# A change to a kernel

A Trainium2 kernel in raw Bass. Each change is traced through the code before it is run; then its result is given, and at the end why.

## The reference

~~~python
import numpy as np
import jax
import jax.numpy as jnp
def _softmax(x, axis=-1):
    return jax.nn.softmax(x, axis=axis)
def _gelu(x):
    return jax.nn.gelu(x, approximate=True)
def _silu(x):
    return jax.nn.silu(x)
def _sigmoid(x):
    return jax.nn.sigmoid(x)
def _layernorm(x, axis=-1, eps=1e-05):
    m = jnp.mean(x, axis=axis, keepdims=True)
    v = jnp.var(x, axis=axis, keepdims=True)
    return (x - m) / jnp.sqrt(v + eps)
def _scatter_add(tgt, idx, src, axis=0):
    return tgt.at[idx].add(src)
def _segment_sum(src, seg, n):
    return jax.ops.segment_sum(src, seg, n)
kernel_name = 'mk_conv_preact_d2_conv_nhwc512_r4_dd1042'
def setup_inputs(seed: int=0):
    np.random.seed(seed)
    _w = jnp.asarray
    def _rec_inputs():
        import jax
        import jax.numpy as jnp
        _gk = jax.random.key(seed)
        x = -0.0002091 + 1 * jax.random.normal(jax.random.fold_in(_gk, 1), (16, 28, 28, 128), jnp.float32)
        return x
    x = _rec_inputs()
    def _L0_conv_setup():
        import jax, jax.numpy as jnp
        import numpy as np
        from jax import lax
        NUM_GROUPS = 32
        key = jax.random.key(seed)
        kx, kw = jax.random.split(key)
        B, H, Wd, Cin = (16, 28, 28, 128)
        filters = 128
        x = jax.random.normal(kx, (B, H, Wd, Cin), dtype=jnp.float32)
        W = jax.random.normal(kw, (3, 3, Cin // NUM_GROUPS, filters), dtype=jnp.float32) * 0.05
        return {'x': x, 'W': W}
    _L0_conv_all = _L0_conv_setup()
    _L0_conv_in = {k: v for k, v in _L0_conv_all.items() if k in ('W',)}
    del _L0_conv_all
    def _L1_conv_setup():
        import jax, jax.numpy as jnp
        import numpy as np
        DIM = 128
        HEADS = 16
        HEAD_DIM = DIM // HEADS
        K = 7
        R = (K - 1) // 2
        SCALE = HEAD_DIM ** (-0.5)
        key = jax.random.key(seed)
        k0, k1, k2, k3 = jax.random.split(key, 4)
        x = jax.random.normal(k0, (8, 56, 56, DIM), jnp.float32)
        w_qkv = jax.random.normal(k1, (DIM, 3 * DIM), jnp.float32) * 0.02
        b_qkv = jnp.zeros((3 * DIM,), jnp.float32)
        rpb = jax.random.normal(k2, (HEADS, 2 * K - 1, 2 * K - 1), jnp.float32) * 0.02
        w_proj = jax.random.normal(k3, (DIM, DIM), jnp.float32) * 0.02
        b_proj = jnp.zeros((DIM,), jnp.float32)
        return {'x': x, 'w_qkv': w_qkv, 'b_qkv': b_qkv, 'rpb': rpb, 'w_proj': w_proj, 'b_proj': b_proj}
    _L1_conv_all = _L1_conv_setup()
    _L1_conv_in = {k: v for k, v in _L1_conv_all.items() if k in ('w_qkv', 'b_qkv', 'rpb', 'w_proj', 'b_proj')}
    del _L1_conv_all
    return {'x': x, 'L0_conv_W': _L0_conv_in['W'], 'L1_conv_w_qkv': _L1_conv_in['w_qkv'], 'L1_conv_b_qkv': _L1_conv_in['b_qkv'], 'L1_conv_rpb': _L1_conv_in['rpb'], 'L1_conv_w_proj': _L1_conv_in['w_proj'], 'L1_conv_b_proj': _L1_conv_in['b_proj']}
def reference(x, L0_conv_W, L1_conv_w_qkv, L1_conv_b_qkv, L1_conv_rpb, L1_conv_w_proj, L1_conv_b_proj):
    import jax
    import jax.numpy as jnp
    def _L0_conv_ref(x, W):
        import jax, jax.numpy as jnp
        import numpy as np
        from jax import lax
        NUM_GROUPS = 32
        return lax.conv_general_dilated(x, W, window_strides=(1, 1), padding='SAME', dimension_numbers=('NHWC', 'HWIO', 'NHWC'), feature_group_count=NUM_GROUPS)
    def _L1_conv_ref(x, w_qkv, b_qkv, rpb, w_proj, b_proj):
        import jax, jax.numpy as jnp
        import numpy as np
        DIM = 128
        HEADS = 16
        HEAD_DIM = DIM // HEADS
        K = 7
        R = (K - 1) // 2
        SCALE = HEAD_DIM ** (-0.5)
        B, H, W, C = x.shape
        qkv = (x @ w_qkv + b_qkv).reshape(B, H, W, 3, HEADS, HEAD_DIM)
        qkv = jnp.transpose(qkv, (3, 0, 4, 1, 2, 5))
        q, k, v = (qkv[0] * SCALE, qkv[1], qkv[2])
        start_h = jnp.clip(jnp.arange(H) - R, 0, H - K)
        start_w = jnp.clip(jnp.arange(W) - R, 0, W - K)
        qi_h = jnp.arange(H)
        qi_w = jnp.arange(W)
        logits = []
        for a in range(K):
            ih = start_h + a
            bh = ih + (K - 1) - qi_h
            for b in range(K):
                iw = start_w + b
                bw = iw + (K - 1) - qi_w
                ks = k[:, :, ih][:, :, :, iw]
                bias = rpb[:, bh][:, :, bw]
                logits.append(jnp.einsum('bnhwd,bnhwd->bnhw', q, ks) + bias[None])
        logits = jnp.stack(logits, axis=-1)
        attn = jax.nn.softmax(logits, axis=-1)
        out = jnp.zeros_like(q)
        i = 0
        for a in range(K):
            ih = start_h + a
            for b in range(K):
                iw = start_w + b
                vs = v[:, :, ih][:, :, :, iw]
                out = out + attn[..., i, None] * vs
                i += 1
        out = jnp.transpose(out, (0, 2, 3, 1, 4)).reshape(B, H, W, C)
        return out @ w_proj + b_proj
    def _gn(v, G=32, eps=1e-05):
        B_, H_, W_, C_ = v.shape
        g = v.reshape(B_, H_, W_, G, C_ // G)
        m = jnp.mean(g, axis=(1, 2, 4), keepdims=True)
        s = jnp.var(g, axis=(1, 2, 4), keepdims=True)
        return ((g - m) / jnp.sqrt(s + eps)).reshape(v.shape)
    def _ln_c(v, eps=1e-06):
        m = jnp.mean(v, axis=-1, keepdims=True)
        s = jnp.var(v, axis=-1, keepdims=True)
        return (v - m) / jnp.sqrt(s + eps)
    def _ln_t(v, eps=1e-05):
        m = jnp.mean(v, axis=-1, keepdims=True)
        s = jnp.var(v, axis=-1, keepdims=True)
        return (v - m) / jnp.sqrt(s + eps)
    def _to_tokens(v):
        B_, H_, W_, C_ = v.shape
        return v.reshape(B_, H_ * W_, C_)
    def _from_tokens(t, like):
        return t.reshape(like.shape)
    x = x + _L0_conv_ref(_gn(x), L0_conv_W)
    x = x + _L1_conv_ref(_gn(x), L1_conv_w_qkv, L1_conv_b_qkv, L1_conv_rpb, L1_conv_w_proj, L1_conv_b_proj)
    return x
_drawn_inputs = setup_inputs
def setup_inputs(seed=0):
    import zlib
    import numpy as np
    out = dict(_drawn_inputs(seed))
    spreads = {'L1_conv_b_qkv': (0.0, 0.416), 'L1_conv_b_proj': (0.0, 0.1)}
    factors = {'L1_conv_w_qkv': 8.0, 'L1_conv_rpb': 8.0, 'L1_conv_w_proj': 2.697}
    for name, (base, spread) in spreads.items():
        noise = np.random.default_rng([zlib.crc32(name.encode()), seed]).standard_normal(out[name].shape)
        drawn = base * np.exp(spread * noise) if base else spread * noise
        out[name] = jnp.asarray(drawn.astype(out[name].dtype))
    for name, factor in factors.items():
        out[name] = (out[name] * factor).astype(out[name].dtype)
    return out
~~~

## The kernel

This version passes the check below. Parts that the changes do not touch are left out, as marked.

~~~python
from contextlib import ExitStack
import concourse.bass as bass
from concourse import mybir
IMAGES, SIDE, CH = 16, 28, 128
POS = SIDE * SIDE
HEADS, HEAD_DIM = 16, 8
WIN, REACH = 7, 3
TABLE = 2 * WIN - 1
HALF = POS // 2
HALF_ROWS = SIDE // 2
NORM_GROUP = 4
PAD = SIDE + 2
PIECES, PIECE = 7, POS // 7
PATCH = 8
# ... lines 15 to 17 left out
PATCHES = OUTER_PATCHES + MIDDLE_PATCHES
CHUNK_Q = PATCH * PATCHES
TILES = 16
OUTER_W, MIDDLE_W, MIDDLE_COL = 16, 10, 9
# ... lines 22 to 25 left out
MIDDLE_FIRST, MIDDLE_ROWS = (0, 12), 19
CHUNK_KEYS = STRIP + 192
PAIRS = ((0, 1), (0, 0), (0, 2), (2, 0), (1, 1), (1, 0))
KEY_SLOTS = (slice(0, 3), slice(4, 6), slice(3, 4))
QUERY_SLOTS = (slice(1, 6, 2), slice(0, 5, 4), slice(2, 3))
HEAD_ROWS = len(PAIRS) * HEAD_DIM
PEAK_ROW = 2 * HEAD_ROWS
HEAD_PAIRS = HEADS // 2
WINDOWS = 14
GROUPS, GROUP_HEADS = 8, 2
GROUP_DIMS = GROUP_HEADS * HEAD_DIM
VALUE_COLS = GROUP_DIMS + GROUP_HEADS
X_RING = 4
# ... lines 39 to 41 left out
PATCH_KEYS = 80
# ... lines 43 to 89 left out
SEL_COLS = 24 * SEL_OUTER + 4 * SEL_MIDDLE
TABLE_SPLIT = 7
TABLE_PARTS = (TABLE_SPLIT * TABLE, (TABLE - TABLE_SPLIT) * TABLE)
# ... lines 93 to 98 left out
def selection_at(a, n, q, j):
    row, col = query_of(a, n, q, j)
    if n < ROWS_OF_PATCHES:
        first = 2 * outer_window(n) - 1
# ... lines 103 to 109 stand in the diff
    c = np.zeros((128, CONSTS), np.float32)
    window = np.zeros((128, BIAS_COLS // HEADS), np.float32)
    p = np.arange(128)
# ... lines 113 to 118 stand in the diff
        for n, at, count in bias_kinds(a):
            if n < ROWS_OF_PATCHES:
                krow, kcol = 2 * outer_window(n) - 1 + p // OUTER_W, OUTER_COL[a] + p % OUTER_W
            else:
                krow, kcol = middle_tile(a, n)[2] + p // MIDDLE_W, MIDDLE_COL + p % MIDDLE_W
            for q in range(PATCH):
                for j in range(count):
# ... lines 126 to 128 left out
                    window[:, at // HEADS + q * count + j] = np.where(seen, 0.0, NEG)
    sel = np.zeros((2, 128, SEL_COLS), np.float32)
    for dh in range(TABLE):
        for dw in range(TABLE):
            part, entry = (0, dh * TABLE + dw) if dh < TABLE_SPLIT else (1, (dh - TABLE_SPLIT) * TABLE + dw)
            for a in range(2):
                for c12 in range(12):
                    k = dw - (WIN - 1) + 16 * a + c12 - OUTER_COL[a]
                    if 0 <= k < OUTER_W:
                        sel[part, entry, (12 * a + c12) * SEL_OUTER + dh * OUTER_W + k] = 1
            for c4 in range(4):
                k = dw - (WIN - 1) + 12 + c4 - MIDDLE_COL
                if 0 <= k < MIDDLE_W:
                    sel[part, entry, 24 * SEL_OUTER + c4 * SEL_MIDDLE + (dh - SEL_MIDDLE_FIRST) * MIDDLE_W + k] = 1
    return c, window, (sel * BF16_ONE).astype(np.uint16)
def build(nc, x, conv_w, w_qkv, b_qkv, rpb, w_proj, b_proj, const, window, select, out):
    F32, BF16 = mybir.dt.float32, mybir.dt.bfloat16
    ALU, ACT, AX = mybir.AluOpType, mybir.ActivationFunctionType, mybir.AxisListType
    SCALE = float(HEAD_DIM) ** -0.5
    x_mid = nc.dram_tensor("x_mid", (IMAGES, CH, POS), F32, kind="Internal").ap()
    q_parts = nc.dram_tensor("q_parts", (2, 2, len(PAIRS), HEAD_DIM, 2, HEAD_PAIRS, CHUNK_Q), BF16, kind="Internal").ap()
    k_parts = nc.dram_tensor("k_parts", (2, 2, len(PAIRS), HEAD_DIM, 2, HEAD_PAIRS, CHUNK_KEYS), BF16, kind="Internal").ap()
    sums = nc.dram_tensor("sums", (2, 8, 2 * CHUNK_Q), F32, kind="Internal").ap()
    ctx = ExitStack()
    with ctx:
        CREDIT = {"weighted": 4, "scores": 1, "selected": 2,
# ... lines 155 to 161 stand in the diff
        bqkv = sb("bqkv", [128, 3])
        wproj = sb("wproj", [128, 2, CH])
        bproj = sb("bproj", [128, 1])
        scratch = sb("scratch", [128, 1])
        mvs = [sb(f"mv{i}", [128, IMAGES, 2]) for i in range(2)]
        smalls = [sb(f"small{i}", [128, 7, IMAGES]) for i in range(2)]
        credits = sb("credits", [128, len(CREDIT)])
        stats = sb("stats", [128, IMAGES, 12])
        wconv = sb("wconv", [128, 9, CH])
        padded = [sb(f"padded{i}", [128, PAD * PAD])[:, :] for i in range(2)]
        bias = sb("bias", [128, BIAS_COLS])
        biasp = sb("biasp", [128, 2, BIAS_PATCHES, PATCH_KEYS], BF16)
        S = sb("S", [128, 4, 512])
        VT = sb("VT", [128, 4, GROUPS, VALUE_COLS])
        mcol = sb("mcol", [128, PATCHES], BF16)
        masked = sb("masked", [128, 2, 128])
        halves = sb("halves", [128, 2, 128])
        packed = sb("packed", [128, PATCHES])
        den = sb("den", [128, 2 * CHUNK_Q])
        xa = sb("xa", [128, POS])
        xn = sb("xn", [128, POS])
        yo = sb("yo", [128, POS])
        late = sb("late", [128, 2 * CHUNK_Q + SEL_COLS // 2])
        SEL_RING = 3
        chosen = [sb("chosen0", [128, SEL_COLS], BF16)[:, :], late[:, 2 * CHUNK_Q:2 * CHUNK_Q + SEL_COLS // 2].bitcast(BF16)]
        sel = late[:, 0:2 * SEL_RING * CHUNK_Q].rearrange("p (c g q t) -> p c g q t", c=SEL_RING, g=2, q=PATCH)
        xr = late[:, 2 * SEL_RING * CHUNK_Q:2 * SEL_RING * CHUNK_Q + POS]
        area = [sb("area0", [128, IMAGES * POS]), sb("area1", [128, 13032])]
# ... lines 190 to 196 left out
        table = [sel[0:TABLE_PARTS[i], 0, i, 0, 0:HEADS] for i in range(2)]
# ... lines 198 to 200 left out
        KP, QP = HEAD_PAIRS * CHUNK_KEYS // 2, HEAD_PAIRS * CHUNK_Q
# ... lines 202 to 209 left out
        normed = part(1, 7520, 2 * CHUNK_Q)
        V = [part(1, 8512 + i * VALUES, VALUES) for i in range(2)]
        qf = part(1, 11072, POS)
        qparts = [part(1, 11856 + i * CHUNK_Q, CHUNK_Q, BF16) for i in range(3)]
        KINDS = [(a, n, at, count) for a in range(2) for n, at, count in bias_kinds(a)]
        def turned_bias(k):
            return PS[:, VALUE + k % 2, 0:64].bitcast(BF16)
        PS = ctx.enter_context(nc.psum_tensor("PS", [128, 8, 512], F32))
        SCORE, SUM, VALUE, PEAK, MISC = 0, 2, 4, 5, 6
        ROWS_IN = 16 * 3
        s = {name: ctx.enter_context(nc.semaphore("s_" + name)) for name in (
# ... lines 221 to 227 stand in the diff
            "var_sum", "sqrt_in", "sqrt_out", "padded_ready", "conv", "conv_added", "stats_in", "stats_out", "wconv_in")}
        def wait(eng, name, k):
            k += CREDIT.get(name, 0)
            assert k >= 0, (name, k)
            eng.wait_ge(s[name], k)
# ... lines 233 to 239 stand in the diff
        PROJECTED = {1: (Q, 0), 3: (Q, 1), 5: (VAL, 0), 7: (VAL, 1), 26: (KEY, 0), 28: (KEY, 1)}
        MISC_PROJECT, MISC_TURN = 13, 8
        SPREAD_FROM = 10
        SPREAD = ({10: (0, 1), 11: (2,), 12: (3,), 13: (4,), 14: (8, 9, 10), 15: (11, 12, 13), 0: (14, 15)},
# ... lines 244 to 252 left out
        STATS_BANK, TURN_BANK, LAST_STATS_BANK = SUM, SUM + 1, MISC + 1
# ... lines 254 to 262 left out
            return [k for k in range(2 * (h - PATCH_SLOT), 2 * (h - PATCH_SLOT) + 2) if 0 <= k < len(PATCH_SOURCES)]
        def chain_at(h, step):
            return [k for k, (_, _, at) in enumerate(CHAINS) if at is not None and at + step == h]
        def unit_bank(u):
            pair = PS[:, VALUE + 2 * (u % 2):VALUE + 2 * (u % 2) + 2, :]
# ... lines 268 to 274 stand in the diff
        LEAD = {5: ("q", 0), 30: ("k", 0), 31: ("k", 1)}
        SECOND = {5: ("k", 0), 7: ("k", 1), 9: ("q", 0)}
        REST = {0: ("k", 0), 1: ("k", 1), 2: ("k", 2), 3: ("k", 3), 4: ("q", 0), 5: ("q", 1)}
        THIRD = {6: ("k", 0), 7: ("k", 1), 8: ("k", 2), 9: ("k", 3), 10: ("q", 0), 11: ("q", 1)}
        def ahead(which):
            return 2 if which in (KEY, "k") else 1
        def misc_order():
            order = [("qkv", 0, which, half) for which in (KEY, Q, VAL) for half in range(2)]
            order += [("qkv", 1, KEY, half) for half in range(2)]
            for c in range(CHUNKS):
                for n in range(TILES):
                    step = n + TILES * (c % 2)
# ... lines 287 to 293 left out
            order += [("project", c) for c in (CHUNKS, CHUNKS + 1)]
# ... lines 295 to 297 left out
        def misc_project(c):
            return MISC_AT["project", c]
        def misc_qkv(i, which, half):
            return MISC_AT["qkv", i, which, half]
# ... lines 302 to 306 left out
        def next_tile(c, n, by):
            return divmod(TILES * c + n + by, TILES)
        def window_for_next(c, n):
            c, n = next_tile(c, n, 1)
            w = new_window(n)
            return None if w is None or c >= CHUNKS else (c, n, WINDOWS * c + w)
        def tiles_until(w):
            c, k = divmod(w, WINDOWS)
# ... lines 315 to 326 stand in the diff
                sp.wait_ge(s["xin_turned"], 2 * (i - X_RING + 1))
                sp.dma_start(xin[b], x[i].rearrange("(k p) c -> p k c", p=PIECE)).then_inc(s[f"xin_in{b}"], 16)
            def keep_middle(m):
                sp.wait_ge(s["conv_added"], 2 * m + 2)
                sp.dma_start(x_mid[m], X[:, m, :]).then_inc(s["x_mid_out"], 16)
                sp.wait_ge(s["x_mid_out"], 16 * (m + 1))
            def load_next(img):
                sp.dma_start(xa[:, :], x_mid[img]).then_inc(s["xa_in"], 16)
            def load_residual(img):
                sp.dma_start(xr[:, :], x_mid[img]).then_inc(s["xr_in"], 16)
# ... lines 337 to 358 left out
            def fill_keys(c):
                if c:
                    wait(sp, "scores", TILES * (c - 1))
# ... lines 362 to 371 left out
            def collect_denominators(c):
                to = sums[(c + 1) % 2]
                wait(sp, "summed", TILES * c)
                for g in range(4):
                    sp.dma_start(to[GROUP_HEADS * g:GROUP_HEADS * (g + 1), :],
                                 sel[32 * g + GROUP_DIMS:32 * g + VALUE_COLS, (c - 1) % SEL_RING, :, :, :].rearrange("p g q t -> p (g q t)")
                                 ).then_inc(s["sums_out"], 16)
            def pack_denominators(c):
                to = sums[(c + 1) % 2]
                wait(sp, "sums_out", 64 * (c + 1))
                sp.dma_start(packed[:, :], to.rearrange("h n -> (h n)").rearrange("(p n) -> p n", p=128)
                             ).then_inc(s["packed_in"], 16)
            def store_reciprocals(c):
                to = sums[(c + 1) % 2]
                wait(sp, "recip", c + 1)
                sp.dma_start(to.rearrange("h n -> (h n)").rearrange("(p n) -> p n", p=128), packed[:, :]
                             ).then_inc(s["recip_out"], 16)
            def spread_reciprocals(c):
                to = sums[(c + 1) % 2]
                wait(sp, "recip_out", 16 * (c + 1))
                wait(sp, "normed", c + 1)
                for g in range(4):
                    src = to[GROUP_HEADS * g:GROUP_HEADS * (g + 1), :].unsqueeze(1).broadcast_to([GROUP_HEADS, HEAD_DIM, 2 * CHUNK_Q])
                    sp.dma_start(den[32 * g:32 * g + GROUP_DIMS, :], src).then_inc(s["den_in"], 16)
            def store(i, img):
                wait(sp, "misc_out", misc_turn(i, 1) + 1)
                sp.dma_start(out[img].rearrange("(k p) c -> p k c", p=PIECE), ot[:, :, :]).then_inc(s["out_done"], 16)
            for i in range(X_RING, 2 * X_RING):
                load_image(i)
            for h in range(SLOTS):
# ... lines 402 to 407 left out
                if h == 18:
                    sp.wait_ge(s["xn_ready"], 1)
# ... lines 410 to 421 left out
            load_residual(IMAGES - 2)
            sp.wait_ge(s["xn_ready"], 2)
# ... lines 424 to 427 left out
            for c in range(CHUNKS):
                i, more = c // 2, c + 1 < CHUNKS
                if c % 2:
                    spread_reciprocals(c - 1)
# ... lines 432 to 434 left out
                    collect_denominators(c)
                    if more:
                        move_maxima(c + 1, 0)
                    pack_denominators(c)
# ... lines 439 to 443 left out
                    store_reciprocals(c)
                    spread_reciprocals(c)
                    if i + 2 < IMAGES:
                        store_keys(i + 2, 0)
                else:
                    fill_keys(c + 1)
                    fill_queries(c + 1)
                    collect_denominators(c)
# ... lines 452 to 456 left out
                    pack_denominators(c)
# ... lines 458 to 460 left out
                    move_maxima(c + 1, 2)
                    store(i, (i + IMAGES - 2) % IMAGES)
                    load_residual((i + IMAGES - 1) % IMAGES)
                    if i + 1 < IMAGES:
# ... lines 465 to 476 stand in the diff
        def _(pool):
            nc.gpsimd.memset(wproj[:, :, :], 0.0).then_inc(s["cleared"], 1)
            for ap, value in ((padded[0], 0.0), (padded[1], 0.0), (den[:, :], 1.0)):
                nc.gpsimd.memset(ap, value).then_inc(s["cleared"], 1)
# ... lines 481 to 491 left out
            for g in range(GROUPS):
                pool.dma_start(wproj[32 * (g % 4):32 * (g % 4) + GROUP_DIMS, g // 4, :], w_proj[GROUP_DIMS * g:GROUP_DIMS * (g + 1), :]
                               ).then_inc(s["pool_loaded"], 16)
            nc.gpsimd.memset(yo[:, :], 0.0).then_inc(s["init"], 1)
# ... lines 496 to 502 left out
            def add_heads(c, n):
                t0, count = tile_of(c % 2, n)[:2]
                T = TILES * c + n
                q = PATCH * count
                wait(pool, "selected", T + 1)
                if n == 0:
                    wait(pool, "normed", c)
                m = masked[:, n % 2, 0:4 * q].rearrange("p (g h a t) -> p g h a t", g=2, h=GROUP_HEADS, a=PATCH)
                nc.gpsimd.tensor_tensor(sel[:, c % SEL_RING, :, :, t0:t0 + count], m[:, :, 0], m[:, :, 1], ALU.add
                                        ).then_inc(s["summed"], 1)
            def add_residual(i):
                if i:
                    wait(pool, "misc_out", misc_project(2 * i - 1) + 1)
                wait(pool, "xr_in", 16 * (i + 1))
                nc.gpsimd.tensor_tensor(yo[:, :], yo[:, :], xr[:, :], ALU.add).then_inc(s["residual"], 1)
            def subtract_lead(i, kind, piece):
                a, h = divmod(piece, 2)
                if kind == "k":
                    wait(pool, "lead", 3 * i + a + 1)
                    v, at = kf[:, a, :], slice(K_PIECE * h, K_PIECE * (h + 1))
                    lead = k1[i % 2][:, CHUNK_KEYS * a + at.start:CHUNK_KEYS * a + at.stop]
                else:
                    wait(pool, "lead", 3 * i + 3)
                    v, at = qf, slice(Q_PIECE * piece, Q_PIECE * (piece + 1))
                    lead = qparts[0][:, at]
                nc.gpsimd.tensor_tensor(v[:, at], v[:, at], lead, ALU.subtract).then_inc(s["rest"], 1)
            def subtract_second(i, kind, piece):
                a, h = divmod(piece, 2)
                if kind == "k":
                    wait(pool, "second", 3 * i + a + 1)
                    at = slice(CHUNK_KEYS * a + K_PIECE * h, CHUNK_KEYS * a + K_PIECE * (h + 1))
                    v, second, third = kf[:, a, K_PIECE * h:K_PIECE * (h + 1)], k23[0][:, at], k23[1][:, at]
                else:
                    wait(pool, "second", 3 * i + 3)
                    at = slice(Q_PIECE * piece, Q_PIECE * (piece + 1))
# ... lines 538 to 544 left out
            nc.gpsimd.memset(sel[:, 1:SEL_RING, :, :, :], 1.0).then_inc(s["init"], 1)
# ... lines 546 to 548 left out
            for c in range(CHUNKS):
                for n in range(TILES):
                    add_heads(c, n)
                    step = n + TILES * (c % 2)
                    if step in REST and c // 2 + 1 < IMAGES:
                        subtract_lead(c // 2 + 1, *REST[step])
                    if step in THIRD and c // 2 + 1 < IMAGES:
# ... lines 556 to 563 stand in the diff
            nc.scalar.activation(scratch[:, 0:1], scratch[:, 0:1], ACT.Copy).then_inc(s["warm"], 1)
            def keep_input(i):
                for side, (first, count) in enumerate(((0, 448), (448, 336))):
                    act.wait_ge(s["xin_turned"], 2 * i + side + 1)
                    nc.scalar.activation(X[:, i, first:first + count], PS[:, turned_at(i)[side], 0:count], ACT.Copy
# ... lines 569 to 574 left out
            for which in range(2):
                of = b_qkv[CH * which:CH * (which + 1)].rearrange("(g l d o) -> d l g o", l=2, d=HEAD_DIM, o=1)
                for d in range(HEAD_DIM):
                    act.dma_start(bqkv[HEADS * d:HEADS * (d + 1), which:which + 1], of[d], allow_slow_non_contiguous=True
                                  ).then_inc(s["loaded"], 16)
# ... lines 580 to 582 left out
            act.wait_ge(s["loaded"], SMALL_LOADS)
            nc.scalar.mul(bqkv[:, 0:1], bqkv[:, 0:1], SCALE).then_inc(s["weights"], 1)
            for which in range(2):
                nc.scalar.activation(wqk[:, which, :].rearrange("p (d l g) -> p l d g", l=2, d=HEAD_DIM),
                                     wqkv[:, CH * which:CH * (which + 1)].rearrange("p (g l d) -> p l d g", l=2, d=HEAD_DIM),
                                     ACT.Copy).then_inc(s["weights"], 1)
            def misc(k):
                wait(act, "misc_in", k + 1)
                return PS[:, MISC + k % 2, 0:HALF]
            def keep(dst, src, func, **kw):
                for d, p in zip(dst, src):
                    last = nc.scalar.activation(d, p, func, **kw)
                last.then_inc(s["misc_out"], 1)
            def keep_qkv(i, which, half):
                p = misc(misc_qkv(i, which, half)).rearrange("p (r c) -> p r c", c=SIDE)
                if which == Q:
# ... lines 599 to 601 left out
                    for r in range(2):
                        for a in range(2):
                            o = q[:, a, 4 * r:4 * r + 4, 21 * half:21 * half + 21]
                            dst.append(o.rearrange("p c (t j) -> p t j c", j=3))
                            src.append(pr[:, :, r, 16 * a:16 * a + 12].rearrange("p t (j c) -> p t j c", j=3))
                    dst.append(q[:, half, :, OUTER_PATCHES:PATCHES].rearrange("p (r c) t -> p r t c", r=2))
                    src.append(pr[:, :, :, 12:16].rearrange("p t r c -> p r t c"))
                    if i and half == 0:
# ... lines 610 to 612 left out
                inner = slice(1 + HALF_ROWS * half, 1 + HALF_ROWS * (half + 1))
                all_rows = slice(0, HALF_ROWS)
# ... lines 615 to 623 left out
                else:
                    for a in range(2):
                        first = max(inner.start, MIDDLE_FIRST[a])
                        last = min(inner.stop, MIDDLE_FIRST[a] + MIDDLE_ROWS)
                        piece(kf[:, a, STRIP:STRIP + MIDDLE_ROWS * MIDDLE_W], MIDDLE_W, MIDDLE_COL,
                              slice(first - MIDDLE_FIRST[a], last - MIDDLE_FIRST[a]),
                              slice(first - inner.start, last - inner.start))
                    if i and half == 0:
                        wait(act, "third", 6 * i - 2)
                keep(dst, src, ACT.Identity, bias=bqkv[:, which:which + 1])
            def keep_lead(i, kind, a):
                if kind == "k":
                    wait(act, "misc_out", misc_qkv(i, KEY, 1) + 1)
                    dst, src = k1[i % 2][:, CHUNK_KEYS * a:CHUNK_KEYS * (a + 1)], kf[:, a, :]
                else:
                    wait(act, "misc_out", misc_qkv(i, Q, 1) + 1)
# ... lines 640 to 651 left out
            def spread_too(c, heads):
# ... lines 653 to 657 left out
                for h in heads:
                    last = nc.scalar.activation(Qbd[:, h, :, :], qparts[0].rearrange("p (a q t) -> p a q t", a=2, q=PATCH)[:, c % 2],
                                                ACT.Copy, scale=cst[:, C_HEAD + h:C_HEAD + h + 1])
                if heads[-1] == order[-1]:
                    last.then_inc(s["qbd_too"], 1)
            def keep_value(w):
# ... lines 664 to 666 left out
                nc.scalar.activation(VT[:, w % 4, :, 0:GROUP_DIMS],
                                     PS[:, VALUE, 0:128].rearrange("p (g c) -> p g c", g=GROUPS),
                                     ACT.Copy).then_inc(s["value_out"], 1)
            def exponentials(c, n):
                cols = HEADS * PATCH * tile_of(c % 2, n)[1]
                wait(act, "biased", TILES * c + n + 1)
                nc.scalar.activation(S[:, n % 4, 0:cols], S[:, n % 4, 0:cols], ACT.Exp).then_inc(s["probs"], 1)
            def keep_projection(c):
                a = c % 2
                p = misc(misc_project(c)).rearrange("p (q t) -> p q t", q=PATCH)
                img = yo[:, :].rearrange("p (t r c) -> p t r c", r=2, c=SIDE)
                dst, src = [], []
                for r in range(2):
                    for half in range(2):
                        dst.append(img[:, 7 * half:7 * half + 7, r, 16 * a:16 * a + 12].rearrange("p t (j c) -> p t j c", j=3))
                        src.append(p[:, 4 * r:4 * r + 4, 21 * half:21 * half + 21].rearrange("p c (t j) -> p t j c", j=3))
# ... lines 683 to 685 left out
            def keep_turned(i, part):
                k = misc_turn(i, part)
                misc(k)
                if part == 0:
                    wait(act, "out_done", 16 * i)
                count = 4 - part
                keep([ot[:, 4 * part:4 * part + count, :]],
                     [PS[0:PIECE, MISC + k % 2, 0:CH * count].rearrange("p (k c) -> p k c", c=CH)], ACT.Copy)
# ... lines 694 to 759 left out
        def _(dve):
            dve_steps = [0]
            def link(ins):
                dve_steps[0] += 1
                ins.then_inc(s["dve_chain"], 1)
                dve.wait_ge(s["dve_chain"], dve_steps[0])
# ... lines 766 to 770 left out
            dve.wait_ge(s["const_in"], 16)
# ... lines 772 to 782 left out
            def moments(k):
                which, q, mv, _, _ = chain_views(k)
                dve.wait_ge(s["stats_out" if which else "stats_in"], 2 * X_RING * (q + 1))
                for i in range(X_RING):
                    last = nc.vector.bn_aggr(mv[:, i, :], stats[:, X_RING * q + i, :].rearrange("p (h k) -> p h k", k=6))
                last.then_inc(s["mean_in"], 1)
            def spreads_of_groups(k):
# ... lines 790 to 795 left out
                nc.vector.tensor_tensor(small[:, 2, :], small[:, 3, :], mv[:, :, 1], ALU.add).then_inc(s["var_in"], 1)
# ... lines 797 to 808 left out
            def normalize(dst, src, img, small, done):
                nc.vector.tensor_scalar(dst, src.rearrange("p (r c) -> p r c", c=SIDE),
                                        small[:, MEAN, :].unsqueeze(2)[:, img, :], small[:, RSTD, :].unsqueeze(2)[:, img, :],
                                        ALU.subtract, ALU.mult).then_inc(s[done], 1)
# ... lines 813 to 815 left out
            def add_conv(h):
                dve.wait_ge(s["conv"], h + 1)
                xh = X[:, h // 2, HALF * (h % 2):HALF * (h % 2) + HALF]
                nc.vector.tensor_tensor(xh, xh, PS[:, h % 2, 0:HALF], ALU.add).then_inc(s["conv_added"], 1)
# ... lines 820 to 824 left out
            def next_image(i, img):
                wait(dve, "xa_in", 16 * (i + 1))
                if i:
                    wait(dve, "misc_in", misc_qkv(i - 1, VAL, 1) + 1)
# ... lines 829 to 837 left out
            def keep_unit(u):
                k, r = divmod(u, 2)
                a, n, at, count = KINDS[k]
                if u == 0:
                    dve.wait_ge(s["pool_loaded"], POOL_LOADS)
# ... lines 843 to 845 left out
                for part in range(3):
                    picked = unit_bank(u)[:, :, 0:48 * count].rearrange("p q (t k h) -> p q t k h", k=3, h=HEADS)[:, :, :, part, :]
                    other = mask[:, 4 * r:4 * r + 4, :].unsqueeze(3).broadcast_to([128, 4, count, HEADS]) if part == 0 else to
                    last = nc.vector.tensor_tensor(to, picked, other, ALU.add)
                    if part < 2:
                        link(last)
                    else:
                        last.then_inc(s["table_kept"], 1)
# ... lines 854 to 863 left out
            def place_patches(k):
# ... lines 865 to 868 left out
                for b, i in slots:
                    last = nc.vector.tensor_copy(biasp[:, b, i, :].rearrange("p (r c) -> p r c", c=MIDDLE_W), src)
                last.then_inc(s["placed"], 1)
            def spread(c, heads):
# ... lines 873 to 877 left out
                for h in heads:
                    last = nc.vector.tensor_scalar(Qbd[:, h, :, :], qparts[0].rearrange(
                        "p (a q t) -> p a q t", a=2, q=PATCH)[:, c % 2], cst[:, C_HEAD + h:C_HEAD + h + 1], None, ALU.mult)
                if heads[-1] == HEADS - 1:
                    last.then_inc(s["qbd"], 1)
            def maxima(c, b):
# ... lines 884 to 887 left out
                nc.vector.tensor_reduce(out=mcol[:, first:first + count],
                                        in_=PS[:, PEAK, 0:PATCH_KEYS * count].rearrange("p (t k) -> p t k", k=PATCH_KEYS),
                                        axis=AX.X, op=ALU.max).then_inc(s["peak_out"], 1)
            def add_bias(c, n):
                cols = HEADS * PATCH * tile_of(c % 2, n)[1]
                T = TILES * c + n
# ... lines 894 to 896 left out
                nc.vector.tensor_tensor(S[:, n % 4, 0:cols], PS[:, SCORE + n % 2, 0:cols], bias[:, at:at + cols], ALU.add
                                        ).then_inc(s["biased"], 1)
            def select_heads(c, n):
                q = PATCH * tile_of(c % 2, n)[1]
                T = TILES * c + n
                wait(dve, "weighted", T + 1)
                wait(dve, "summed", T - 1)
                src = PS[:, SUM + n % 2, 0:4 * q].rearrange("p (g h q) -> p g h q", g=2, h=GROUP_HEADS)
                mask = cst[:, C_OUT:C_OUT + GROUP_HEADS].unsqueeze(1).unsqueeze(3).broadcast_to([128, 2, GROUP_HEADS, q])
                nc.vector.tensor_tensor(masked[:, n % 2, 0:4 * q].rearrange("p (g h q) -> p g h q", g=2, h=GROUP_HEADS), src, mask,
                                        ALU.mult).then_inc(s["selected"], 1)
            def invert(c):
                wait(dve, "packed_in", 16 * (c + 1))
                nc.vector.reciprocal(packed[:, :], packed[:, :]).then_inc(s["recip"], 1)
            def divide(c):
                wait(dve, "den_in", 64 * c)
                if c:
                    wait(dve, "misc_in", misc_project(c - 1) + 1)
                nc.vector.tensor_tensor(normed[:, :], sel[:, (c - 2) % SEL_RING, :, :, :].rearrange("p g q t -> p (g q t)"),
                                        den[:, :], ALU.mult).then_inc(s["normed"], 1)
# ... lines 917 to 925 left out
            nc.vector.tensor_tensor(wconv[:, :, :], wconv[:, :, :], group.unsqueeze(1).broadcast_to([128, 9, CH]), ALU.mult
# ... lines 927 to 929 left out
            for h in range(SLOTS):
# ... lines 931 to 952 left out
                if h in FIRST_SPREAD:
                    count, first_heads_left = FIRST_SPREAD[h], sum(n for at, n in FIRST_SPREAD.items() if at < h)
                    spread(0, first_heads[first_heads_left:first_heads_left + count])
# ... lines 956 to 960 left out
                if h == 29:
                    nc.vector.memset(PS[:, SUM:SUM + 2, :], 0.0).then_inc(s["init"], 1)
                if h == 30:
                    spread(1, spread_for(SPREAD, 1, False))
# ... lines 965 to 971 left out
            for c in range(CHUNKS):
                for n in range(TILES):
                    if TILES * c + n + 1 < TILES * CHUNKS:
# ... lines 975 to 977 left out
                    target = c + 2 if n >= SPREAD_FROM else c + 1
                    if n in SPREAD[c % 2] and target < CHUNKS:
                        spread(target, SPREAD[c % 2][n])
                    if FIRST_BANK <= n < FIRST_BANK + CHUNK_BANKS and c + 1 < CHUNKS:
# ... lines 982 to 996 stand in the diff
            pe.wait_ge(s["const_in"], 16)
            def turn_input(i, side):
                if side == 0:
                    pe.wait_ge(s[f"xin_in{i % X_RING}"], 16 * (i // X_RING + 1))
# ... lines 1001 to 1004 left out
                for k in (range(4), range(4, PIECES))[side]:
                    o = PS[:, turned_at(i)[side], PIECE * (k % 4):PIECE * (k % 4) + PIECE]
                    last = nc.tensor.transpose(o, xin[i % X_RING][:, k, :], cst[0:PIECE, C_ID:C_ID + PIECE])
                last.then_inc(s["xin_turned"], 1)
            def group_sum(k, variance):
                which, q, _ = CHAINS[k]
                images = slice(X_RING * q, X_RING * (q + 1))
# ... lines 1012 to 1014 left out
                if k == len(CHAINS) - 1:
                    wait(pe, "misc_out", MISC_FIRST)
                if variance:
                    pe.wait_ge(s["var_in"], k + 1)
                    mm(PS[:, bank, 0:X_RING], group, smalls[which][:, 2, images], start=True, stop=True).then_inc(s["var_sum"], 1)
                else:
                    pe.wait_ge(s["mean_in"], k + 1)
                    mm(PS[:, bank, 0:X_RING], group, mvs[which][:, images, 0], start=True, stop=True).then_inc(s["mean_sum"], 1)
            def convolve(h, taps):
                m, half = divmod(h, 2)
# ... lines 1025 to 1029 left out
                for tap in taps:
                    r, c = tap // 3 + HALF_ROWS * half, tap % 3
                    last = mm(PS[:, h % 2, 0:HALF], wconv[:, tap, :], image[:, r:r + HALF_ROWS, c:c + SIDE],
                              start=tap == 0, stop=tap == 8)
                if taps[-1] == 8:
                    last.then_inc(s["conv"], 1)
            def project_qkv(i, which, half):
                k = misc_qkv(i, which, half)
                if which == KEY and half == 0:
                    wait(pe, "xn_ready", i + 1)
                if k > 1:
                    wait(pe, "misc_out", k - 1)
                weights = wqk[:, which, :] if which < VAL else wqkv[:, CH * VAL:CH * (VAL + 1)]
                mm(PS[:, MISC + k % 2, 0:HALF], weights, xn[:, HALF * half:HALF * half + HALF],
                   start=True, stop=True).then_inc(s["misc_in"], 1)
            def pick_unit(u):
                k, r = divmod(u, 2)
                a, n, at, count = KINDS[k]
                if u == 0:
                    pe.wait_ge(s["table_split"], 2)
                    pe.wait_ge(s["pool_loaded"], POOL_LOADS)
                if u > 1:
                    pe.wait_ge(s["table_kept"], u - 1)
                for q in range(4):
                    for j in range(count):
                        o = unit_bank(u)[:, q, 48 * j:48 * j + 48]
                        first = selection_at(a, n, 4 * r + q, j)
                        for i in range(2):
                            last = mm(o, chosen[i][0:TABLE_PARTS[i], first:first + 128], tparts[i],
                                      start=i == 0, stop=i == 1)
                last.then_inc(s["table_picked"], 1)
# ... lines 1061 to 1067 left out
            def turn_values(c, n, w):
                if n == 0 and c % 2 == 0:
                    wait(pe, "misc_out", misc_qkv(c // 2, VAL, 1) + 1)
# ... lines 1071 to 1073 left out
                nc.tensor.transpose(PS[:, VALUE, 0:128], V[c // 2 % 2][:, key:key + 128], ident
                                    ).then_inc(s["value_in"], 1)
            def score_tile(c, n):
                a, T = c % 2, TILES * c + n
# ... lines 1078 to 1088 left out
                for g in range(HEAD_PAIRS):
                    last = mm(PS[:, SCORE + n % 2, cols * g:cols * (g + 1)], key_rows[a][0:PEAK_ROW + 1, g, key:key + 128],
                              query_rows[a][0:PEAK_ROW + 1, :, g, :, t0:t0 + count], start=True, stop=True)
                last.then_inc(s["scores"], 1)
            def patch_scores(c, b):
# ... lines 1094 to 1101 left out
                mm(PS[:, PEAK, 0:PATCH_KEYS * count], identb[:, :], biasp[:, a, table_first:table_first + count, :],
# ... lines 1103 to 1105 left out
                for i in range(count):
                    key, col, width = patch_keys(a, first + i)
                    rows = keys[:, key:key + 8 * width].rearrange("p (r c) -> p r c", c=width)
                    last = mm(PS[:, PEAK, PATCH_KEYS * i:PATCH_KEYS * (i + 1)], queries[:, :, first + i],
                              rows[:, :, col:col + MIDDLE_W], start=False, stop=i == count - 1)
                last.then_inc(s["peak_in"], 1)
            def weigh(c, n):
                T = TILES * c + n
# ... lines 1114 to 1120 left out
                for g in range(GROUPS):
                    at = q * (g // 4)
                    last = mm(PS[32 * (g % 4):32 * (g % 4) + VALUE_COLS, SUM + n % 2, at:at + q], VT[:, w % 4, g, :],
                              S[:, n % 4, q * g:q * (g + 1)], start=True, stop=True)
                last.then_inc(s["weighted"], 1)
            def project_out(c, g):
                k = misc_project(c)
                if g == 0:
                    wait(pe, "normed", c + 1)
                    wait(pe, "misc_out", k - 1)
                last = mm(PS[:, MISC + k % 2, 0:CHUNK_Q], wproj[:, g, :], normed[:, CHUNK_Q * g:CHUNK_Q * (g + 1)],
                          start=g == 0, stop=g == 1)
                if g:
                    last.then_inc(s["misc_in"], 1)
            def turn_image(i, part):
                k = misc_turn(i, part)
                if part == 0:
                    wait(pe, "residual", i + 1)
                wait(pe, "misc_out", k - 1)
                for p in range(4 - part):
                    at = PIECE * (4 * part + p)
                    last = nc.tensor.transpose(PS[0:PIECE, MISC + k % 2, CH * p:CH * p + CH], yo[:, at:at + PIECE], ident)
                last.then_inc(s["misc_in"], 1)
# ... lines 1144 to 1148 left out
            for h in range(SLOTS):
# ... lines 1150 to 1159 left out
                for at in (h, h + 0.5):
                    if at in FIRST_QKV:
                        if at == min(FIRST_QKV):
                            pe.wait_ge(s["loaded"], SMALL_LOADS)
# ... lines 1164 to 1193 left out
            for c in range(CHUNKS):
                for n in range(TILES):
                    if TILES * c + n + 2 < TILES * CHUNKS:
# ... lines 1197 to 1200 left out
                    if FIRST_BANK <= n < FIRST_BANK + CHUNK_BANKS and c + 1 < CHUNKS:
                        patch_scores(c + 1, n - FIRST_BANK)
                    if MISC_PROJECT <= n < MISC_PROJECT + 2:
                        project_out(c, n - MISC_PROJECT)
                    step = n + TILES * (c % 2)
                    if step in PROJECTED and c // 2 + ahead(PROJECTED[step][0]) < IMAGES:
                        project_qkv(c // 2 + ahead(PROJECTED[step][0]), *PROJECTED[step])
                    if MISC_TURN <= step < MISC_TURN + 2:
                        turn_image(c // 2, step - MISC_TURN)
# ... lines 1210 to 1220 stand in the diff
    import numpy as np
    import concourse.bacc as bacc
    from concourse.bass_utils import run_bass_kernel_spmd
    given = {
        "x": np.ascontiguousarray(x).reshape(IMAGES, POS, CH), "conv_w": np.ascontiguousarray(L0_conv_W),
        "w_qkv": np.ascontiguousarray(L1_conv_w_qkv), "b_qkv": np.ascontiguousarray(L1_conv_b_qkv),
        "rpb": np.ascontiguousarray(L1_conv_rpb), "w_proj": np.ascontiguousarray(L1_conv_w_proj),
        "b_proj": np.ascontiguousarray(L1_conv_b_proj),
    }
    given["const"], given["window"], given["select"] = constants()
# ... lines 1231 to 1236 left out
~~~

## The check

Each version is built for the chip and then run in the instruction-level simulator with its race detector on. The run must end, and the outputs must be finite and agree with the reference within bounds. A version can fail by a data race, a semaphore race, a deadlock, NaN or inf, wrong values, a read of memory that it has not written, or a refusal by the build. The simulator fills memory that was never written with NaN and refuses most reads of bytes that still belong to an earlier tile.

## Change 1, to the kernel above

~~~diff
--- before.py
+++ after.py
@@ -103,7 +103,7 @@
         return (12 * a + col - 16 * a) * SEL_OUTER + (first - row + WIN - 1) * OUTER_W
     first = middle_tile(a, n)[2]
     return 24 * SEL_OUTER + (col - 12) * SEL_MIDDLE + (first - row + WIN - 1 - SEL_MIDDLE_FIRST) * MIDDLE_W
-C_ID, C_GROUP, C_HEAD, C_OUT, CONSTS = 0, 128, 256, 272, 274
+C_ID, C_GROUP, C_HEAD, C_OUT, C_SUM, CONSTS = 0, 128, 256, 272, 274, 402
 BF16_ONE = 0x3F80
 def constants():
     import numpy as np
@@ -113,6 +113,8 @@
     c[:, C_ID:C_ID + 128] = np.eye(128)
     c[:, C_GROUP:C_GROUP + 128] = p[:, None] // NORM_GROUP == p[None] // NORM_GROUP
     c[:, C_HEAD:C_HEAD + HEADS] = (p % HEADS)[:, None] == np.arange(HEADS)[None]
+    head_of_row = np.where(p % 32 < GROUP_DIMS, p % 32 // HEAD_DIM, 0)
+    c[:, C_SUM:C_SUM + 128] = p[:, None] == (p // 32 * 32 + GROUP_DIMS + head_of_row)[None]
     own = np.where(p % 32 < GROUP_DIMS, p % 32 // HEAD_DIM, p % 32 - GROUP_DIMS)
     c[:, C_OUT:C_OUT + GROUP_HEADS] = own[:, None] == np.arange(GROUP_HEADS)[None]
     for a in range(2):
@@ -155,7 +157,8 @@
                   "value_out": 1, "summed": 1, "normed": 1, "out_done": 1}
         def sb(name, shape, dt=F32):
             return ctx.enter_context(nc.sbuf_tensor(name, shape, dt))
-        cst = sb("cst", [128, CONSTS])
+        cst = sb("cst", [128, C_SUM])
+        sum_rows = sb("sum_rows", [128, 128])
         identb = sb("identb", [128, 128], BF16)
         wqkv = sb("wqkv", [128, 3 * CH])
         wqk = sb("wqk", [128, 2, CH])
@@ -221,7 +224,7 @@
             "misc_in", "misc_out", "rows_in0", "rows_in1", "first_in", "outer_in", "middle_in", "scores", "biased", "probs",
             "weighted", "selected", "summed", "qbd", "qbd_too", "peak_in", "peak_out", "value_in", "value_out", "lead", "rest",
             "second", "third", "k_stored", "q_stored", "sums_out", "packed_in", "recip", "recip_out", "den_in", "normed",
-            "xa_in", "xr_in", "residual", "out_done", "xn_ready",
+            "xa_in", "xr_in", "residual", "out_done", "xn_ready", "last_sums", "last_normed",
             "init", "spaces", "weights", "scratch", "warm", "cleared", "x_mid_out", "pool_loaded", "const_in", "loaded",
             "xin_in0", "xin_in1", "xin_in2", "xin_in3", "xin_turned", "xin_kept", "table_in", "table_split",
             "table_picked", "table_kept", "rounded", "turned", "placed", "dve_chain", "mean_in", "mean_sum", "var_in",
@@ -233,7 +236,7 @@
         ident, group = cst[:, C_ID:C_ID + 128], cst[:, C_GROUP:C_GROUP + 128]
         MEAN, RSTD = 0, 1
         INITS, SPACES, WEIGHTS = 10, 5, 3
-        SMALL_LOADS, POOL_LOADS = 16 * (3 + 2 * HEAD_DIM), 16 * (GROUPS + 2 + 1)
+        SMALL_LOADS, POOL_LOADS = 16 * (4 + 2 * HEAD_DIM), 16 * (GROUPS + 2 + 1)
         MISC_FIRST, CHUNKS = 8, 2 * IMAGES
         block = ctx.enter_context(nc.Block())
         Q, KEY, VAL = range(3)
@@ -268,7 +271,7 @@
             return pair.rearrange("p b n -> p (b n)").rearrange("p (q n) -> p q n", q=4)
         def spread_for(split, a, late):
             return [h for n, heads in split[1 - a if late else a].items() for h in heads if (n < SPREAD_FROM) == late]
-        FIRST_BANK, RECIPROCAL, NORMALIZE, NEXT_IMAGE, RESIDUAL = 1, 14, 11, 24, 2
+        FIRST_BANK, RECIPROCAL, LAST_RECIPROCAL, NORMALIZE, NEXT_IMAGE, RESIDUAL = 1, 14, 8, 11, 24, 2
         MAXIMA = ((4, slice(0, 24), "first_in"), (7, slice(24, OUTER_PATCHES), "outer_in"),
                   (9, slice(OUTER_PATCHES, PATCHES), "middle_in"))
         K_PIECE, Q_PIECE = CHUNK_KEYS // 2, CHUNK_Q
@@ -315,12 +318,13 @@
             return TILES * c + max(n for n in range(TILES) if tile_of(0, n)[4] == k) + 1
         @block.sync
         def _(sp):
-            sp.dma_start(cst[:, :], const).then_inc(s["const_in"], 16)
+            sp.dma_start(cst[:, :], const[:, 0:C_SUM]).then_inc(s["const_in"], 16)
             for b in range(X_RING):
                 sp.dma_start(xin[b], x[b].rearrange("(k p) c -> p k c", p=PIECE)).then_inc(s[f"xin_in{b}"], 16)
             sp.dma_start(wqkv[:, :], w_qkv).then_inc(s["loaded"], 16)
             sp.dma_start(bqkv[:, VAL:VAL + 1], b_qkv[CH * VAL:CH * (VAL + 1)].rearrange("(p o) -> p o", o=1)
                          ).then_inc(s["loaded"], 16)
+            sp.dma_start(sum_rows[:, :], const[:, C_SUM:CONSTS]).then_inc(s["loaded"], 16)
             sp.dma_start(bproj[:, :], b_proj.rearrange("(p o) -> p o", o=1)).then_inc(s["loaded"], 16)
             def load_image(i):
                 b = i % X_RING
@@ -465,12 +469,7 @@
                         store_queries(i + 1, 1)
                         store_queries(i + 1, 2)
                     store_reciprocals(c)
-            collect_denominators(2 * IMAGES)
-            pack_denominators(2 * IMAGES)
-            store_reciprocals(2 * IMAGES)
-            spread_reciprocals(2 * IMAGES)
             store(IMAGES, IMAGES - 2)
-            load_residual(IMAGES - 1)
             store(IMAGES + 1, IMAGES - 1)
             wait(sp, "out_done", 16 * (IMAGES + 2))
         @block.gpsimd
@@ -556,8 +555,7 @@
                         subtract_second(c // 2 + 1, *THIRD[step])
                     if step == RESIDUAL:
                         add_residual(c // 2)
-            for i in range(IMAGES, IMAGES + 2):
-                add_residual(i)
+            add_residual(IMAGES)
         @block.scalar
         def _(act):
             act.wait_ge(s["scratch"], 1)
@@ -982,15 +980,23 @@
                         maxima(c + 1, n - FIRST_BANK)
                     if n + TILES * (c % 2) == NEXT_IMAGE and c // 2 + 2 < IMAGES:
                         next_image(c // 2 + 2, c // 2 + 2)
-                    if n == RECIPROCAL:
+                    if n == (RECIPROCAL if c + 1 < CHUNKS else LAST_RECIPROCAL):
                         invert(c)
                     if n == NORMALIZE:
                         divide(c)
             for n in range(TILES - 2, TILES):
                 select_heads(CHUNKS - 1, n)
-            divide(2 * IMAGES)
-            invert(2 * IMAGES)
-            divide(2 * IMAGES + 1)
+            divide(CHUNKS)
+            last = sel[:, (CHUNKS - 1) % SEL_RING, :, :, :].rearrange("p g q t -> p (g q t)")
+            for g in range(2):
+                half = slice(CHUNK_Q * g, CHUNK_Q * (g + 1))
+                wait(dve, "normed", CHUNKS + 1)
+                dve.wait_ge(s["last_sums"], g + 1)
+                link(nc.vector.reciprocal(den[:, half], PS[:, SCORE + g, 0:CHUNK_Q]))
+                nc.vector.tensor_tensor(xn[:, half], last[:, half], den[:, half], ALU.mult).then_inc(s["last_normed"], 1)
+            wait(dve, "misc_out", misc_project(CHUNKS + 1) + 1)
+            wait(dve, "xa_in", 16 * IMAGES)
+            nc.vector.tensor_tensor(yo[:, :], yo[:, :], xa[:, :], ALU.add).then_inc(s["residual"], 1)
         @block.tensor
         def _(pe):
             mm = nc.tensor.matmul
@@ -1210,11 +1216,22 @@
                     if n or c:
                         weigh(*next_tile(c, n, -1))
             weigh(CHUNKS - 1, TILES - 1)
+            wait(pe, "summed", TILES * CHUNKS)
+            last = sel[:, (CHUNKS - 1) % SEL_RING, :, :, :].rearrange("p g q t -> p (g q t)")
+            for g in range(2):
+                mm(PS[:, SCORE + g, 0:CHUNK_Q], sum_rows[:, :], last[:, CHUNK_Q * g:CHUNK_Q * (g + 1)], start=True, stop=True
+                   ).then_inc(s["last_sums"], 1)
             for part in range(2):
                 turn_image(IMAGES, part)
-            for c in range(2 * IMAGES, 2 * IMAGES + 2):
-                for g in range(2):
-                    project_out(c, g)
+            for g in range(2):
+                project_out(CHUNKS, g)
+            k = misc_project(CHUNKS + 1)
+            wait(pe, "misc_out", k - 1)
+            for g in range(2):
+                pe.wait_ge(s["last_normed"], g + 1)
+                last = mm(PS[:, MISC + k % 2, 0:CHUNK_Q], wproj[:, g, :], xn[:, CHUNK_Q * g:CHUNK_Q * (g + 1)],
+                          start=g == 0, stop=g == 1)
+            last.then_inc(s["misc_in"], 1)
             for part in range(2):
                 turn_image(IMAGES + 1, part)
 def kernel(x, L0_conv_W, L1_conv_w_qkv, L1_conv_b_qkv, L1_conv_rpb, L1_conv_w_proj, L1_conv_b_proj):
~~~

### Trace

1. The diff, hunk by hunk.
   - `CONSTS` grows from 274 to 402, with a 128-wide block at `C_SUM` = 274.
   - `constants()` fills that block with a 0/1 row-picking matrix.
   - `cst` stays 274 wide, and `sum_rows` [128,128] fp32 is new.
   - Semaphores `last_sums` and `last_normed` are new. `SMALL_LOADS` counts 4 loads instead of 3. `LAST_RECIPROCAL` = 8.
   - SP loads `cst` from `const[:, 0:C_SUM]` and loads `sum_rows` on `loaded`.
   - The SP tail loses collect, pack, store and spread for index 32, and `load_residual(15)`.
   - The Pool tail keeps `add_residual(16)` only.
   - DVE inverts at n = 8 in chunk 31. Its tail reads PSUM banks 0 and 1, and writes `den`, `xn` and `yo`.
   - The PE tail adds two matmuls into banks 0 and 1, and projects the last chunk from `xn`.

2. Shapes. Each half of the outer query slots holds 21 patches (`21 * half:21 * half + 21`). The middle slots `OUTER_PATCHES:PATCHES` receive 7 row pairs. That gives 49 patches and `CHUNK_Q` = 392, which agrees with `packed`: 8·784/128 = 49. A 392-column fp32 output is 1568 bytes and fits one 2 KiB bank. `xn` has 784 columns = 2·392, so both halves fit.

3. Is the picking matrix oriented correctly? A matmul computes lhsT.T @ rhs, so out[m] = sum over k of `sum_rows[k, m]`·last[k]. The column for m has its one at k = 32·(m//32) + 16 + head. For m = 9 that is row 17, head 1. For m = 40 (8 within its block) it is 32+16+1 = 49. The old path took rows `32 * g + GROUP_DIMS` onward and broadcast each over 8 rows, which is the same map. Rows 16 to 31 of each block use head 0, a row that holds a real denominator.

4. Could unused rows bring NaN into the 128-row contraction? `weigh` writes rows 0 to 17 of each block. Rows 18 to 31 of banks `SUM` and `SUM + 1` come from the memset at h == 29, which is 0. The `C_OUT` mask there is also 0, because `own` runs from 2 to 15. Hence `sel` is 0 in those rows, and `xn` becomes 0 times a finite reciprocal. `wproj` was cleared and holds weights only in rows 0 to 15 of each block, so the rest contributes nothing.

5. Does `sum_rows` arrive before PE reads it? The loads on `loaded` are wqkv, the bqkv value column, sum_rows and bproj, plus 16 small ones: 20·16 = `SMALL_LOADS`. PE runs `pe.wait_ge(s["loaded"], SMALL_LOADS)` before its first qkv, long before the tail. `c` is made with `CONSTS` columns, so the slice 274:402 exists in the array. The DRAM declaration in `kernel` is left out.

6. PE tail, banks 0 and 1. `wait(pe, "summed", TILES * CHUNKS)` is 512 plus credit 1 = 513: one initial credit plus 32·16 `add_heads`. The last `add_heads` follows `selected`, after DVE's last `select_heads`, which waits on `weighted` for tile 511. Before that, DVE read the scores in `add_bias`, and `exponentials` waited on `biased`. The wait inside `weigh` is left out. However, `add_bias` for tile 511 runs in DVE's loop, before the post-loop selects on a FIFO queue, and its output feeds the exponentials PE consumed. No score read remains when banks 0 and 1 are overwritten.

7. Does the early invert at n = 8 of chunk 31 block? `invert(31)` waits for `packed_in` 512.
   - SP needs `spread_reciprocals(30)`: `normed` 32, met by the credit and divides 0..30. Divide 30 ran in chunk 30.
   - `collect_denominators(31)` needs `summed` 497, whose last tile, (30,15), is selected about n = 1 of chunk 31, given the two-tile lag shown by the tail selects.
   - `pack_denominators(31)` needs 64·32 on `sums_out`.

   None needs DVE past n = 8. Lines 432 to 434 of SP are left out; the printed neighbour `move_maxima(c + 1, 0)` is guarded by `more`, false here.

8. `den` and `normed`. Divide 31 at n = 11 needs `den_in` 64·31. The spread for 31 waits for `normed` 33, so it follows divide 31 and cannot fill that wait early. `divide(CHUNKS)` needs 64·32, supplied by spreads 0..31, and `misc_in` for project 31. It reads slot 30 % 3 = 0. DVE then runs `wait(dve, "normed", CHUNKS + 1)` = 34 = credit + 33 divides, so its own read of `den` is complete before `reciprocal` overwrites it. The DMA writes were already awaited.

9. The read after write through `den`: a same-engine chain needs a semaphore, as the Trainium skill's Vector page warns. `link(nc.vector.reciprocal(...))` increments and waits on `dve_chain` before the multiply. The reciprocal has one PSUM input, and the multiply has two SBUF inputs starting at partition 0. While DVE reads bank 0, PE may write bank 1; distinct banks do not collide.

10. Is `xn` still wanted? The last reader is `project_qkv(15, VAL, 1)`, step 7 of pair 14, chunk 28. `divide(32)` waited on `misc_in` past project 31, later in the misc order. The last `next_image` is at chunk 27. `last` itself is slot 31 % 3 = 1, ordered to DVE through `summed` and then `last_sums`.

11. PE projection. `project_out(32, g)` waits for `normed` 34, available. For project 33, PE waits on `misc_out` k−1 for its bank, then on `last_normed` 1 and 2, one per half. Start and stop match g = 0 and 1, and one `misc_in` increment is kept. `k` and `last` are local rebinding; the helpers define their own.

12. Is the residual now taken from the right image? `add_residual(i)` finishes image i−2, so the removed call for 17 used image 15. `next_image(15, 15)` is the last user of `xa` and waits for 16·16 on `xa_in`; the tail waits for the same. The printed `normalize` form writes a separate destination; the rest of the body of `next_image`, after its waits, and the `load_next` calls are left out. Residual loads are 1 + 16 = 17, which suits `add_residual(16)`.

13. Could the `residual` increment from DVE meet PE's wait for 17? DVE first waits for `misc_out` of project 33. PE issues that after `turn_image(16)`, whose wait already took Pool's 17. `turn_image(17)` then needs 18, supplied by DVE. The same wait orders ACT's writes of `yo`, and the image-16 transposes precede them in misc order.

14. Removed waits: nothing remaining asks for index-32 `packed_in`, `recip_out` or an 18th `xr_in`. The final stores still depend on misc turns. The new tensor adds 512 bytes per partition; several sizes are left out, so no total can be formed.

15. Weighing: no fault follows from the printed lines. The riskiest new access is the overwrite of `den`, closed by the `normed` wait of 34 and the `link`. What could still sink it is SBUF space or an unseen reuse of `xa`. The forecast is a pass.

Verdict before the run: it passes the check (chance of passing: 87 in 100).

### Result

The version passed the check. It also gave the right result on a Trainium2 chip.

## Why change 1 passed

A near version produced NaN or inf:

~~~text
NonfiniteError: den has 25088 nonfinite elements, 50%
~~~

From that version to this one:

~~~diff
--- before.py
+++ after.py
@@ -114,6 +114,6 @@
     c[:, C_GROUP:C_GROUP + 128] = p[:, None] // NORM_GROUP == p[None] // NORM_GROUP
     c[:, C_HEAD:C_HEAD + HEADS] = (p % HEADS)[:, None] == np.arange(HEADS)[None]
-    spread = (p[:, None] // 32 == p[None] // 32) & (p[:, None] % 32 == GROUP_DIMS + p[None] % 32 // HEAD_DIM)
-    c[:, C_SUM:C_SUM + 128] = spread & (p[None] % 32 < GROUP_DIMS)
+    head_of_row = np.where(p % 32 < GROUP_DIMS, p % 32 // HEAD_DIM, 0)
+    c[:, C_SUM:C_SUM + 128] = p[:, None] == (p // 32 * 32 + GROUP_DIMS + head_of_row)[None]
     own = np.where(p % 32 < GROUP_DIMS, p % 32 // HEAD_DIM, p % 32 - GROUP_DIMS)
     c[:, C_OUT:C_OUT + GROUP_HEADS] = own[:, None] == np.arange(GROUP_HEADS)[None]
~~~

The weak point is the unused half of each 32-partition block. `mm(PS[:, SCORE + g, 0:CHUNK_Q], sum_rows[:, :], ...)` writes all 128 output partitions, and `nc.vector.reciprocal(den[:, half], PS[:, SCORE + g, 0:CHUNK_Q])` inverts all of them, although only the first 16 of each 32 carry head dimensions. The Trainium skill states that a matmul computes `lhsT.T @ rhs`, so a `sum_rows` column with no one in it gives an output row of zeros.

The near version masked its matrix with `(p[None] % 32 < GROUP_DIMS)`, which leaves 64 of the 128 columns empty. Their sums are 0, and the reciprocal of 0 is not finite. The message fits: 64·392 = 25088, which is 50% of the 128·392 = 50176 elements that one reciprocal writes.

In this version `head_of_row = np.where(p % 32 < GROUP_DIMS, p % 32 // HEAD_DIM, 0)` gives every column exactly one 1. Columns 16 to 31 of a block pick row 16, the denominator of the block's first head. Their reciprocals are finite, and the cleared rows of `wproj` keep these rows of `xn` out of the projection.

The rule comes from the code's arithmetic, and the message confirms it. The same version gave the right result on the chip.

The trace in hindsight. The forecast was right. Steps 3 and 4 decided it: rows 16 to 31 of each block "use head 0, a row that holds a real denominator", so `xn` there is a product with "a finite reciprocal". That is exactly what the near version lacked.

The recount holds: 20·16 loads, `summed` 513, `normed` 34, 17 residual loads, and 18 for the last `residual` wait.

The closing step named the `den` overwrite as the riskiest access. The near version shows that the empty columns were the closer danger, and steps 3 and 4 had already closed it.

Steps 5, 6, 7, 12 and 14 touched left-out lines: the declaration of `const`, the wait in `weigh`, part of SP's loop, the `xa` loads and the SBUF total. The pass settles that the build accepts the space and that the simulator saw no race there.

To carry over. When a reciprocal is moved onto the full 128-partition output of a selection matmul, check that every column of the selecting matrix picks a nonzero row, including columns whose result is later multiplied by zero weights.
